# A change to a kernel

A Trainium2 kernel in raw Bass. Each change is traced through the code before it is run; then its result is given, and at the end why.

## The inputs

From the reference program:

~~~python
kernel_name = 'mk_adaln_ffn_d2_seqx_r8_3b3c16'
~~~

The reference program's inputs, by name, type and shape:

~~~text
x: float32 [32, 32, 256]
itok_B_0_7: int32 [32]
L0_cond_weights: float32 [8, 32, 32]
L0_ffn_Wr: float32 [8, 256]
L0_ffn_Wg: float32 [8, 176, 256]
L0_ffn_Wu: float32 [8, 176, 256]
L0_ffn_Wd: float32 [8, 256, 176]
L1_cond_Wg: float32 [256, 1024]
L1_cond_Wu: float32 [256, 1024]
L1_cond_Wd: float32 [1024, 256]
L1_cond_Ag: float32 [8, 256, 16]
L1_cond_Bg: float32 [8, 16, 1024]
L1_cond_Au: float32 [8, 256, 16]
L1_cond_Bu: float32 [8, 16, 1024]
L1_cond_Ad: float32 [8, 1024, 16]
L1_cond_Bd: float32 [8, 16, 256]
L1_ffn_router_w: float32 [16, 256]
L1_ffn_w_gate: float32 [16, 256, 176]
L1_ffn_w_up: float32 [16, 256, 176]
L1_ffn_w_down: float32 [16, 176, 256]
L1_ffn_sh_gate: float32 [256, 704]
L1_ffn_sh_up: float32 [256, 704]
L1_ffn_sh_down: float32 [704, 256]
L1_ffn_sh_gate_w: float32 [256, 1]
~~~

## The kernel

This version passes the check below. Parts that the changes do not touch are left out, as marked.

~~~python
from contextlib import ExitStack
import numpy as np
import concourse.bass as bass
from concourse import mybir
F32 = mybir.dt.float32
F32R = mybir.dt.float32r
BF16 = mybir.dt.bfloat16
I32 = mybir.dt.int32
U32 = mybir.dt.uint32
ALU = mybir.AluOpType
ACT = mybir.ActivationFunctionType
AX_X = mybir.AxisListType.X
P = 128
H = 256
KH = H // P
B, S = 32, 32
N = B * S
NT = N // P
HALF = N // 2
# ... lines 20 to 23 left out
E0, K0 = 8, 2
CAP = max(1, int(1.25 * (N * 2 / E0)))
ED = 2
ES = E0 - ED
# ... lines 28 to 32 left out
Q_COLS = Q_TILES + Q_TILES % 2
# ... lines 34 to 39 left out
L0, COND, SH = 0, 1, 2
STAGES = (L0, COND, SH)
NC = {L0: ED + 1, COND: I_COND // P, SH: -(-I_SH // P)}
C0 = {st: sum(NC[o] for o in STAGES if o < st) for st in STAGES}
SLOT_TILES = N * K1 // P + E1 - 1
# ... lines 45 to 48 left out
GU_N = 2 * I_EXP
SLOT_COLS = SLOT_TILES + SLOT_TILES % 2
ROUTE_N = 2 * SLOT_COLS
NA = 4
OH_HALF = K1 // 2
ON_PE = 5
LATE = (2, 3, 0, 1)
# ... lines 56 to 60 left out
REST_AT = P // 2
Q_PART = P, P, REST_AT + I_REST
Q_KW = sum(Q_PART)
Q_GU, Q_DN = KH * Q_KW, 2 * H
DENSE_W = 2 * KH * P + H
# ... lines 66 to 69 left out
SM_BD = SM_A + KH * 2 * P
SM_SPLIT = SM_BD + H
# ... lines 72 to 95 left out
def build(nc, d):
    with ExitStack() as ctx:
        def sb(name, shape, dt=F32):
            return ctx.enter_context(nc.sbuf_tensor(name, shape, dt))
        def sem(name):
            return ctx.enter_context(nc.semaphore(name))
# ... lines 102 to 108 left out
        def sb_under(name, shape, dt):
            with nc.sbuf_tensor(name, shape, dt) as store:
                return store
        w1_raw = sb_under("w1_raw", [P, E1 * GU_N], F32)
# ... lines 113 to 121 left out
        w1_dn = sb("w1_dn", [P, E1 * 2 * H])
        def carve(store, sizes):
            at, parts_of = 0, []
            for n in sizes:
# ... lines 126 to 132 stand in the diff
        wsel8 = wsel8.rearrange("p (t d j) -> p t d j", t=NT, d=S)
        wblk = wblk.rearrange("p (t b d) -> p t b d", t=NT, b=BG)
        comb_b = [comb_b0, comb_b1]
        x_tok, la = carve(w1_dn[:, X_TOK_AT:], [NT * H, 2 * N])
        la_hi, small_hi, la_lo = carve(lora_store, [2 * N, SM_SPLIT, 2 * N])
        small_lo = lora_store[:, E1 * 2 * H - SM_SPLIT:]
        x_tok = x_tok.rearrange("p (t h) -> p t h", t=NT)
        la = la.rearrange("p (j n) -> p j n", j=2)
# ... lines 141 to 146 stand in the diff
        routers = sb("routers", [P, R_N])
        wsub = sb("wsub", [P, SUBJ, S])
        xT = sb("xT", [P, KH, N])
        in_hi1 = E1 * GU_N - K1 * NT * E1 - KH * N
        act_f, r_kept = carve(w1_hi1_f[:, in_hi1:], [KH * N, K1 * NT * E1])
        act_f = act_f.rearrange("p (k n) -> p k n", k=KH)
        r_kept = r_kept.rearrange("p (k t e) -> p k t e", k=K1, t=NT)
# ... lines 154 to 162 left out
        q_hA, q_hC = (q_hA0, q_hA1), (q_hC0, q_hC1)
# ... lines 164 to 168 left out
        r_max = sb("r_max", [P, NT])
        r_lg_ex = sb("r_lg_ex", [P, 2 * NT * (E1 + 1 + K1)])
        r_lg, r_ex = (v.rearrange("p (t e) -> p t e", t=NT) for v in carve(r_lg_ex, [NT * (E1 + 1 + K1)] * 2))
        r_w = sb("r_w", [P, NT, K1])
        r_logit = sb("r_logit", [P, NT, LOGIT1])
        r_sum = sb("r_sum", [P, NT])
        r_rec = sb("r_rec", [P, NT])
        r_choose = sb("r_choose", [P, H])
        r_gate, r_top, r_idx = (v.rearrange("p (t e) -> p t e", t=NT) for v in carve(r_choose, [NT * E1, NT * 8, NT * 8]))
        r_idx = r_idx.bitcast(U32)
        r_idf = sb("r_idf", [P, NT, 8])
        r_oh = sb("r_oh", [P, K1, NT, E1])
        r_ohb = sb("r_ohb", [P, K0, NT, E0], BF16)
        comb = sb("comb", [P, NT, ED])
# ... lines 183 to 209 left out
        get = sb("get", [P, SLOT_TILES], I32)
# ... lines 211 to 215 left out
        hid = [sb(f"hid{i}", [P, HALF]) for i in range(2)]
        hid_parts = sb_under("hid_parts", [P, 4 * HALF], F32)
        hid_hi = [sb(f"hid_hi{i}", [P, HALF], F32R) for i in range(2)]
        hid_lo = [sb(f"hid_lo{i}", [P, HALF], F32R) for i in range(2)]
# ... lines 220 to 253 left out
        Y = [[bank(f"y{m}{s}") for s in range(2)] for m in range(KH)]
        GU = [[bank(f"gu{s}{j}") for j in range(2)] for s in range(2)]
        HA = GU[1]
        logit_ps, rank_ps, slot0_ps = GU[1][0], GU[1][1], Y[1][1][:, 0:2 * Q_COLS]
# ... lines 258 to 266 left out
        gu_ps = [GU[0][i][:, 0:GU_N] for i in range(2)]
        hidT_ps = [GU[1][0][0:HALF_I, i * H:(i + 1) * H] for i in range(2)]
        out_ps = [Y[0][i][:, 0:H] for i in range(2)]
# ... lines 270 to 279 stand in the diff
        q_wa, q_wp, q_sum, s_y0 = sem("q_first_weighted_act"), sem("q_first_weighted_pool"), sem("q_rows_summed"), sem("y0_done")
        s_w1 = [sem(f"w1_split_landed{k}") for k in range(W1_PIECES)]
        s_w1d, s_gu1h, s_gu1l = sem("w1_down_landed"), sem("w1_hi1_ready"), sem("w1_lo1_ready")
# ... lines 283 to 297 left out
        s_whi, s_whd = sem("w_hi_ready"), sem("w_hi_down_ready")
        s_wg, s_w = sem("w_gate_up_split"), sem("w_split")
        s_small = sem("small_split")
        s_g, s_u, s_d = sem("gate_done"), sem("up_done"), sem("down_done")
        s_silu, s_prod, s_h = sem("silu_done"), sem("prod_done"), sem("hid_done")
        s_hh, s_hl = sem("hid_hi_done"), sem("hid_lo_done")
# ... lines 304 to 309 left out
        s_logit, s_lgc, s_rlg, s_exp = sem("logits_done"), sem("logits_read"), sem("shifted_ready"), sem("exp_done")
        s_oh, s_rank = sem("onehot_ready"), sem("rank_done")
        s_cmb, s_sprd, s_sprS = sem("comb_ready"), sem("comb_spread"), sem("comb_spread_sbuf")
# ... lines 313 to 326 left out
        def half(s):
            return slice(s * HALF, (s + 1) * HALF)
        def w_of(c):
# ... lines 330 to 335 stand in the diff
        def out_pair(q):
            return q_out2[q % 4]
        def out_shared(p):
# ... lines 339 to 359 left out
        def rows(tail):
            return slice(SH_TAIL if tail else 0, P)
# ... lines 362 to 370 left out
        def wait_pos(eng, s, v):
            if not isinstance(v, int) or v > 0:
                eng.wait_ge(s, v)
        @block.sync
        def _(sp):
# ... lines 376 to 384 left out
            def raw_first(st):
                for c in range(C0[st], C0[st] + 2):
                    raw(st, c, c % 2)
            raw_first(L0)
            sp.dma_start(idx_i[:], d["idx"].broadcast_to([P, B])).then_inc(s_in["idx"], 16)
            sp.dma_start(cst[:], d["cst"]).then_inc(s_in["cst"], 16)
# ... lines 391 to 397 stand in the diff
                    sp.wait_ge(q_get, 1)
                elif q > 2:
                    sp.wait_ge(q_dn2, q - 2)
                sp.dma_start(q_dn[q % 3], d["w0s"][q, :, Q_GU:]).then_inc(q_dw[q % 3], 16)
# ... lines 402 to 405 left out
            sp.wait_ge(s_zero, 1)
            sp.dma_start(d["y_k"][0:N * K0].rearrange("(p r) h -> p r h", p=P),
                         zeros.unsqueeze(1).broadcast_to([P, N * K0 // P, H])).then_inc(s_cleared, 16)
            sp.wait_ge(s_x0c, 4)
            sp.dma_start(d["x2"].rearrange("(t p) h -> p t h", p=P), x_rows).then_inc(s_x0, 16)
            sp.dma_start(small, d["small"]).then_inc(s_in["small"], 16)
            sp.dma_start(xT[:], d["xT"]).then_inc(s_in["xT"], 16)
            raw(COND, C0[COND], C0[COND] % 2)
# ... lines 414 to 420 stand in the diff
            for t in range(NT):
                sp.dma_start(q_y[t], d["y_k"][0:N * K0].rearrange("(n k) h -> n k h", k=K0)[t * P:(t + 1) * P]
                             ).then_inc(s_fin[t], 16)
            raw(COND, C0[COND] + 1, (C0[COND] + 1) % 2)
            sp.wait_ge(s_h, 2 * NC[L0])
            sp.wait_ge(s_y0, 2)
            def w1_piece(k):
                n = W1_EXP * GU_N
                sp.dma_start(w1_raw[:, k * n:(k + 1) * n], d["w1_gu"][:, k * n:(k + 1) * n]).then_inc(s_w1[k], 16)
# ... lines 430 to 454 left out
            for w in (tail_cols, dn_cols(SH)):
                sp.dma_start(w_raw[par][:, w], d["w"][SH][c - C0[SH], :, w]).then_inc(s_raw[par], 16)
# ... lines 457 to 466 left out
        def _(pool):
            nc.gpsimd.memset(zeros, 0.0).then_inc(s_zero, 1)
            pool.wait_ge(s_in["wsub"], 16)
            pool.wait_ge(s_soh, 1)
            select_subject(nc.gpsimd, slice(NT // 2, NT)).then_inc(s_ws8, 1)
            def low(st, c, par):
                for rounded, split, w in ((s_whi, s_wg, gu_cols(st)), (s_whd, s_w, dn_cols(st))):
                    pool.wait_ge(rounded, c + 1)
                    nc.gpsimd.tensor_tensor(w_lo[par][:, w], w_raw[par][:, w], w_hi[par][:, w].bitcast(F32),
                                            ALU.subtract).then_inc(split, 1)
            low(L0, 0, 0)
            low(L0, 1, 1)
            pool.wait_ge(s_in["cst1"], 16)
            nc.gpsimd.tensor_copy(row_e[:], cst1[:, CT_ROW:CT_ROW + P].unsqueeze(2).broadcast_to([P, P, NT])).then_inc(s_ct, 1)
# ... lines 481 to 493 stand in the diff
                if i >= Q_XG:
                    pool.wait_ge(q_turn, 1)
                nc.gpsimd.indirect_dma_start(q_xg[j], None, d["x2"], bass.IndirectOffsetOnAxis(ap=get[:, i:i + 1], axis=0)
                                             ).then_inc(q_in[q], 16)
            def scatter0(i, rows):
# ... lines 499 to 501 left out
            pool.wait_ge(q_get, 1)
            for i in range(Q_TILES):
                gather0(i)
            pool.wait_ge(s_cleared, 16)
# ... lines 506 to 514 left out
            pool.wait_ge(s_in["small"], 16)
            nc.gpsimd.tensor_copy(small_hi[:], small).then_inc(s_small, 1)
            pool.wait_ge(s_small, 1)
            nc.gpsimd.tensor_tensor(small_lo[:], small, small_hi[:].bitcast(F32),
                                    ALU.subtract).then_inc(s_small, 1)
            for t in range(1, NT, 2):
                pool.wait_ge(s_fin[t], 16)
                nc.gpsimd.tensor_scalar(q_y[t][:, 0], q_y[t][:, 0], r_w[:, t, 0:1], None, ALU.mult).then_inc(q_wp, 1)
            def w1_low(q):
                pool.wait_ge(s_w1h, q + 1)
                w = split_cols(q)
                nc.gpsimd.tensor_tensor(w1_lo[:, w], w1_raw[:, w], w1_hi[:, w].bitcast(F32),
                                        ALU.subtract).then_inc(s_w1l, 1)
            def gu1_low(q):
                pool.wait_ge(s_gu1h, q + 1)
                w = split_cols(q)
                nc.gpsimd.tensor_tensor(w1_lo1[:, w], w1_raw1[:, w], w1_hi1[:, w].bitcast(F32),
                                        ALU.subtract).then_inc(s_gu1l, 1)
# ... lines 533 to 560 left out
                step(i, i % RING)
        @block.scalar
        def _(act):
            A = nc.scalar
            def round_gate_up(st, c, par):
                act.wait_ge(s_raw[par], 8 * (c - par) + 16)
                wait_pos(act, s_d if st == COND else s_u, 2 * c - 2)
                w = gu_cols(st)
                A.activation(w_hi[par][:, w], w_raw[par][:, w], ACT.Copy).then_inc(s_whi, 1)
            def round_down(st, c, par):
                wait_pos(act, s_d, 2 * c - 2)
                w = dn_cols(st)
                A.activation(w_hi[par][:, w], w_raw[par][:, w], ACT.Copy).then_inc(s_whd, 1)
# ... lines 574 to 576 left out
            def silu_of(st, n, s, tail=False):
                act.wait_ge(*((s_u, n + 1) if tail else (s_g, n + 1)))
                wait_pos(act, s_prod, n - 1)
                gate = pair(st, n, s)[s if tail else 0][0:SH_TAIL if tail else P]
                A.activation(silu[s][rows(tail)], gate, ACT.Silu).then_inc(s_silu, 1)
            def hid_high(st, n, s, tail=False):
                if st == L0:
# ... lines 584 to 592 stand in the diff
                        silu_of(st, 2 * c + s, s)
                        hid_high(st, 2 * c + s, s)
                        if s == (nxt == COND):
# ... lines 596 to 603 left out
            for s in range(2):
                act.wait_ge(s_xc, s + 1)
                for m in range(KH):
                    A.activation(act_f[:, m, half(s)], Y[m][s][:], ACT.Copy).then_inc(s_actf, 1)
            for s in range(2):
                for m in range(KH):
# ... lines 610 to 616 stand in the diff
            def q_round(q):
                act.wait_ge(q_rw[q % 2], 16 * (q // 2 + 1))
                if q >= 2:
                    act.wait_ge(q_gu, 3 * (q - 1))
                A.activation(q_hi[q % 2][:, 0:Q_GU], q_raw[q % 2][:, 0:Q_GU], ACT.Copy).then_inc(q_whi, 1)
            def q_turned(q):
                hi = q_xe[q % 2][0]
                act.wait_ge(q_turn, q + 1)
                if q % 2:
                    A.activation(hi[:, :, OWN:CAP], q_two, ACT.Copy).then_inc(q_xh, 1)
                else:
                    A.activation(hi[:, :, 0:2 * P], q_two, ACT.Copy)
                    A.activation(hi[:, :, 2 * P:CAP], q_one[:, :, 0:OWN], ACT.Copy)
                    A.activation(q_xe[1][0][:, :, 0:OWN], q_one[:, :, OWN:P], ACT.Copy).then_inc(q_xh, 1)
            def q_silu(q):
                act.wait_ge(q_gu, 3 * q + 1)
                if q:
                    act.wait_ge(q_hid, 2 * q)
                A.activation(q_siluA, q_gu_ps[0], ACT.Silu).then_inc(q_act, 1)
                act.wait_ge(q_gu, 3 * q + 3)
                A.activation(q_siluC[REST_AT:REST_AT + I_REST], q_gu_ps[2][0:I_REST], ACT.Silu).then_inc(q_act, 1)
            def q_rows(q):
                act.wait_ge(q_dn2, q + 1)
                if q >= 4:
                    act.wait_ge(q_st[(q - 4) // 2], 16 * PAIR_TILES)
                A.activation(out_pair(q), q_out2_ps[:], ACT.Copy).then_inc(q_o2, 1)
            def first_weighted(t):
                act.wait_ge(s_fin[t], 16)
# ... lines 645 to 679 stand in the diff
            round_weights(COND, C0[COND], C0[COND] % 2)
            for s in range(2):
                for m in range(KH):
                    act.wait_ge(s_x1, s * KH + m + 1)
                    A.activation(act_hi[:, m, half(s)], xT[:, m, half(s)], ACT.Copy).then_inc(s_acth, 1)
            for s in range(2):
                for j in range(2):
                    act.wait_ge(s_lam, 2 * s + j + 1)
                    A.activation(la_hi[:, j, half(s)], la[:, j, half(s)], ACT.Copy).then_inc(s_lah, 1)
            def w1_high(q):
                act.wait_ge(s_w1[q], W1_BEFORE[q] + 32)
                w = split_cols(q)
                A.activation(w1_hi[:, w], w1_raw[:, w], ACT.Copy).then_inc(s_w1h, 1)
            def gu1_high(w):
                A.activation(w1_hi1[:, w], w1_raw1[:, w], ACT.Copy).then_inc(s_gu1h, 1)
# ... lines 695 to 700 left out
            for s in range(2):
                act.wait_ge(s_lam, 4 + s + 1)
                A.activation(la_hi[:, 0, half(s)], la[:, 0, half(s)], ACT.Copy).then_inc(s_lah, 1)
            for s in range(2):
                act.wait_ge(s_bd, s + 1)
                for m in range(KH):
                    A.activation(act_f[:, m, half(s)], Y[m][s][:], ACT.Copy).then_inc(s_actf, 1)
            c = C0[SH]
            def turned(b):
                act.wait_ge(s_x2t, b + 1)
                A.activation(x_tok[:, 2 * b:2 * b + 2].rearrange("p t h -> p (t h)"), turn_ps[:],
                             ACT.Copy).then_inc(s_x2c, 1)
# ... lines 713 to 771 left out
            for u in LATE:
                s, tail = u % 2, u >= 2
# ... lines 774 to 780 left out
            for t in range(ON_PE, NT):
                for k in range(K1):
                    A.activation(diag(t, k), cst[:, CS_ID:CS_ID + P], ACT.Copy, scale=r_w[:, t, k:k + 1]).then_inc(s_diag, 1)
        @block.vector
        def _(dve):
            count = [0]
            def chain(ins):
                count[0] += 1
                ins.then_inc(s_chain, 1)
                dve.wait_ge(s_chain, count[0])
# ... lines 791 to 795 left out
            V.tensor_tensor(subj_oh[:], cst0[:, CI_IOTA:CI_IOTA + SUBJ].unsqueeze(1).broadcast_to([P, NT, SUBJ]),
                            idx_t[:].unsqueeze(2).broadcast_to([P, NT, SUBJ]), ALU.is_equal).then_inc(s_soh, 1)
            dve.wait_ge(s_soh, 1)
            dve.wait_ge(s_in["wsub"], 16)
            for q in range(4):
# ... lines 801 to 807 left out
                V.tensor_tensor(wblk[:, t], wsel[:, t].unsqueeze(2).broadcast_to(dim),
                                blkm.unsqueeze(1).unsqueeze(3).broadcast_to(dim), ALU.mult).then_inc(s_blk, 1)
# ... lines 810 to 815 left out
            def act_low(base, src):
                for s in range(2):
                    for m in range(KH):
# ... lines 819 to 844 stand in the diff
                                       r_idf[:, :, k].unsqueeze(2).broadcast_to([P, NT, ne]), ALU.is_equal)
            def product(st, n, s, out, tail=False):
                dve.wait_ge(s_u, n + 1)
                dve.wait_ge(s_silu, n + 1)
                up = pair(st, n, s)[s if tail else 1]
                V.tensor_tensor(out[rows(tail)], silu[s][rows(tail)], up[rows(tail)], ALU.mult).then_inc(s_prod, 1)
            def weigh(c, s):
                n = 2 * c + s
                dve.wait_ge(s_prod, n + 1)
                if c < ED:
# ... lines 855 to 870 stand in the diff
                hid_low(n, s, tail)
            def units(st, first):
# ... lines 873 to 883 stand in the diff
            for k in range(K0):
                ins = V.scalar_tensor_tensor(out=r_kept[:, k, :, 0:E0], in0=rank[:, k], scalar=float(CAP),
                                             in1=r_ohb[:, k], op0=ALU.is_le, op1=ALU.mult)
            chain(ins)
# ... lines 888 to 890 left out
            for k in range(K0):
                ins = V.tensor_tensor(at_slot[:, k], rank[:, k, :, ED:E0], off, ALU.add)
            ins.then_inc(s_rkr, 1)
            dve.wait_ge(s_rkr, 1)
            for k in range(K0):
                ins = V.tensor_tensor(at_slot[:, k], at_slot[:, k], r_kept[:, k, :, ED:E0], ALU.mult)
            chain(ins)
            for k in range(K0):
                ins = V.reduce_sum(slot_k[:, k], at_slot[:, k], axis=AX_X)
# ... lines 900 to 905 left out
            dim = [P, Q_COLS, K0, NT]
            V.tensor_tensor(oh_row0, row_e[:].unsqueeze(2).broadcast_to([P, P, K0, NT]),
                            place[:, 0, 0:K0].unsqueeze(1).broadcast_to([P, P, K0, NT]), ALU.is_equal)
            chain(V.tensor_tensor(oh_tile0, tile_e[:, 0:Q_COLS].unsqueeze(2).broadcast_to(dim),
                                  place[:, 1, 0:K0].unsqueeze(1).broadcast_to(dim), ALU.is_equal))
# ... lines 911 to 923 stand in the diff
            chain(V.reduce_sum(got[:, rows0], slot0_ps.rearrange("p (j c) -> p c j", j=2)[:, rows0], axis=AX_X))
            chain(V.tensor_scalar(get_i[:, rows0], got[:, rows0], -1.0, 0.0, ALU.add, ALU.max))
            V.tensor_scalar(get[:, rows0], get_i[:, rows0], N - 1, None, ALU.bitwise_and).then_inc(q_get, 1)
            chain(V.scalar_tensor_tensor(out=empty[:, rows0], in0=got[:, rows0], scalar=0.0,
                                         in1=cst1[:, CT_DUMP0:CT_DUMP0 + Q_TILES], op0=ALU.is_equal, op1=ALU.mult))
            chain(V.tensor_scalar(choice[:, rows0], get_i[:, rows0], N.bit_length() - 1, None, ALU.arith_shift_right))
            dve.wait_ge(q_get, 1)
# ... lines 931 to 936 stand in the diff
                if q % 2:
                    V.tensor_tensor(lo[:, :, OWN:CAP], q_two, hi[:, :, OWN:CAP], ALU.subtract).then_inc(q_xl, 1)
                else:
                    V.tensor_tensor(lo[:, :, 0:2 * P], q_two, hi[:, :, 0:2 * P], ALU.subtract)
                    V.tensor_tensor(lo[:, :, 2 * P:CAP], q_one[:, :, 0:OWN], hi[:, :, 2 * P:CAP], ALU.subtract)
                    V.tensor_tensor(q_xe[1][1][:, :, 0:OWN], q_one[:, :, OWN:P], q_xe[1][0][:, :, 0:OWN].bitcast(F32),
                                    ALU.subtract).then_inc(q_xl, 1)
            def q_hidden(q):
                rest = slice(REST_AT, REST_AT + I_REST)
                dve.wait_ge(q_act, 2 * q + 1)
                dve.wait_ge(q_gu, 3 * q + 2)
                if q >= 2:
                    dve.wait_ge(q_dn2, q - 1)
                V.tensor_tensor(q_hA[q % 2][:, expert_cols(q)], q_siluA, q_gu_ps[1], ALU.mult).then_inc(q_hid, 1)
                dve.wait_ge(q_act, 2 * q + 2)
                V.tensor_tensor(q_hC[q % 2][rest, expert_cols(q)], q_siluC[rest], q_gu_ps[2][rest], ALU.mult).then_inc(q_hid, 1)
            def q_shared(p):
                dve.wait_ge(q_dn1, p + 1)
                if p >= 2:
                    dve.wait_ge(q_st[p - 2], 16 * PAIR_TILES)
                V.tensor_copy(out_shared(p), q_out1_ps).then_inc(q_o1, 1)
            def q_weights_low(q):
                dve.wait_ge(q_whi, q + 1)
# ... lines 960 to 968 stand in the diff
                    q_turned_low(q + 1)
                if q and q % 2 == 0:
                    q_shared(q // 2 - 1)
                if q + 2 < ES:
                    q_weights_low(q + 2)
                if q < 2:
                    for s in range(2):
# ... lines 976 to 993 stand in the diff
                V.scalar_tensor_tensor(out=q_y[t][:, 0], in0=q_y[t][:, 1], scalar=r_w[:, t, 1:2], in1=q_y[t][:, 0],
                                       op0=ALU.mult, op1=ALU.add).then_inc(q_sum, 1)
            dve.wait_ge(s_in["xT"], 16)
            for s in range(2):
                dve.wait_ge(s_y0, s + 1)
                for m in range(KH):
                    V.tensor_tensor(xT[:, m, half(s)], xT[:, m, half(s)], Y[m][s][:], ALU.add).then_inc(s_x1, 1)
                for m in range(KH):
                    dve.wait_ge(s_acth, 4 + s * KH + m + 1)
                    V.tensor_tensor(act_lo[:, m, half(s)], xT[:, m, half(s)], act_hi[:, m, half(s)].bitcast(F32),
                                    ALU.subtract).then_inc(s_actl, 1)
            dve.wait_ge(s_cb16, 3)
            def keep_adapter(j, s, ps):
                mask = lmask[:, s * B // 2:(s + 1) * B // 2].unsqueeze(2).broadcast_to([P, B // 2, S])
                V.tensor_tensor(la[:, j, half(s)].rearrange("p (b t) -> p b t", t=S),
                                ps[:].rearrange("p (b t) -> p b t", t=S), mask, ALU.mult).then_inc(s_lam, 1)
            def lora_low(j, s, done):
                dve.wait_ge(s_lah, done)
                V.tensor_tensor(la_lo[:, j, half(s)], la[:, j, half(s)], la_hi[:, j, half(s)].bitcast(F32),
                                ALU.subtract).then_inc(s_lal, 1)
# ... lines 1014 to 1051 left out
            for t in range(NT):
                ins = V.max(r_top[:, t, :], r_logit[:, t, 0:E1])
            chain(ins)
            for t in range(NT):
                ins = V.max_index(r_idx[:, t, :], r_top[:, t, :], r_logit[:, t, 0:E1])
# ... lines 1057 to 1064 left out
            peak = r_top[:, :, 0:1]
# ... lines 1066 to 1205 left out
            def late_product(u):
                n, tail = 2 * (c + NA) + LATE.index(u), u >= 2
# ... lines 1208 to 1244 left out
        def _(pe):
            T = nc.tensor
# ... lines 1247 to 1250 left out
            def parts(t, *ix):
                return tuple(a[ix] for a in t)
            ACTV, SMALL, LA = (act_hi, act_lo), (small_hi, small_lo), (la_hi, la_lo)
            A = slice(None)
# ... lines 1255 to 1272 left out
            def x_by_rows():
                pe.wait_ge(s_actf, 2 * KH)
                for t in range(NT):
                    last = T.matmul(row_ps[t // 2][:, t % 2 * H:(t % 2 + 1) * H], wblk[:, t].rearrange("p b d -> p (b d)"),
                                    x_tok[:, t], start=True, stop=True)
                    if t % 2:
                        last.then_inc(s_x0t, 1)
            def slots0():
                pe.wait_ge(s_oh0, 1)
                pe.wait_ge(s_x0c, 4)
                for k in range(K0):
                    for t in range(NT):
# ... lines 1285 to 1304 stand in the diff
                pe.wait_ge(q_in[q], 16 * len(tiles_of))
                for i, out in tiles_of:
                    for k in range(KH):
                        last = T.transpose(out[:, k], q_xg[i % Q_XG][:, k * P:(k + 1) * P], eye)
                last.then_inc(q_turn, 1)
            def q_gate_up(q):
# ... lines 1311 to 1317 stand in the diff
                    pe.wait_ge(s_prod, 4)
                at = 0
                for ps, n in zip(q_gu_ps, Q_PART):
                    for k in range(KH):
                        w = slice(k * Q_KW + at, k * Q_KW + at + n)
                        last = mm3(ps[0:n], (q_hi[b][:, w], q_lo[b][:, w]), [v[:, k] for v in q_xe[b]], k == 0, k == KH - 1)
                    last.then_inc(q_gu, 1)
                    at += n
            def q_down(q):
                b, of = q % 2, q_dn[q % 3]
                pe.wait_ge(q_hid, 2 * q + 2)
# ... lines 1329 to 1331 left out
                else:
                    pe.wait_ge(s_sprS, 4)
                if b == 0 and q:
                    pe.wait_ge(q_o1, q // 2)
                def product(ps, at, start, stop):
                    T.matmul(ps, q_hA[b][:, at:at + P], of[:, 0:H], start=start, stop=False)
                    return T.matmul(ps, q_hC[b][:, at:at + P], of[:, H:2 * H], start=False, stop=stop)
                if b:
                    product(q_out1_ps, 0, False, True).then_inc(q_dn1, 1)
# ... lines 1341 to 1344 left out
                last.then_inc(q_dn2, 1)
# ... lines 1346 to 1363 left out
            def gate_up(st, c, par, s, lora=False, between=None, tail=False):
                n, K = 2 * c + s, KIN[st]
                back = 2 if st == L0 or tail and s == 1 else 1
                if s == 0:
                    pe.wait_ge(s_wg, c + 1)
                if not (lora and s == 1):
                    wait_pos(pe, s_silu, n + 1 - back)
                    if st == L0 or between:
                        wait_pos(pe, s_prod, n + 1 - back)
                if tail:
                    for k in range(K):
                        last = mm3(GU[0][s][:], parts((w_hi[par], w_lo[par]), A, slice(k * P, (k + 1) * P)),
                                   parts(ACTV, A, k, half(s)), k == 0, k == K - 1)
                    last.then_inc(s_u, 1)
                    return
                for j, done in ((0, s_g), (1, s_u)):
                    if j and between:
                        between()
                    if j and st != L0 and not between and not (lora and s == 1):
                        wait_pos(pe, s_prod, n + 1 - back)
                    for k in range(K):
                        if k == KH and lora:
                            pe.wait_ge(s_lal, 2 * s + j + 1)
                        x = parts(ACTV, A, k, half(s)) if k < KH else parts(LA, A, j, half(s))
                        off = (j * K + k) * P
                        last = mm3(pair(st, n, s)[j][:], parts(w_of(c)[1:], A, slice(off, off + P)),
                                   x, k == 0, k == K - 1)
                    last.then_inc(done, 1)
            def down(st, c, par, s, start=False, stop=False, tail=False):
# ... lines 1393 to 1400 stand in the diff
                        pe.wait_ge(s_prod, 2 * C0[COND] + 2)
# ... lines 1402 to 1408 stand in the diff
            def middle(st, c, par, start=False, stop=False):
                gate_up(st, c, par, 0)
                down(st, c - 1, 1 - par, 1, start=start)
                gate_up(st, c, par, 1)
# ... lines 1413 to 1426 left out
            pe.wait_ge(s_actl, KH)
            gate_up(L0, 0, 0, 0)
            pe.wait_ge(s_actl, 2 * KH)
# ... lines 1430 to 1455 stand in the diff
            for s in range(2):
                for j in range(2):
                    for k in range(KH):
# ... lines 1459 to 1488 left out
            def spread_gate(s):
                pe.wait_ge(s_cmb, 2)
# ... lines 1491 to 1625 left out
            def late_gate_up(s):
# ... lines 1627 to 1630 left out
                for j, done in ((0, s_g), (1, s_u)):
                    for k in range(KH):
                        off = (j * KH + k) * P
                        ins = mm3(late_ps[s][j][:], parts((w_hi[k4 % 2], w_lo[k4 % 2]), A, slice(off, off + P)),
                                  parts(ACTV, A, k, half(s)), k == 0, k == KH - 1)
                    ins.then_inc(done, 1)
            def late_tail(s):
                k5 = c + NA + 1
                pe.wait_ge(s_wg, k5 + 1)
                for k in range(KH):
                    ins = mm3(late_ps[2 + s][0][:], parts((w_hi[k5 % 2], w_lo[k5 % 2]), A, slice(k * P, (k + 1) * P)),
                              parts(ACTV, A, k, half(s)), k == 0, k == KH - 1)
                ins.then_inc(s_u, 1)
            def late_down(q, s, tail):
                par, u = (c + q) % 2, 2 * (q - NA) + s
                pe.wait_ge(s_prod, 2 * (c + NA) + LATE.index(u) + 1)
                for t in range(NT // 2):
                    ins = T.matmul(Y[t // 2][s][:, (t % 2) * H:(t % 2 + 1) * H],
# ... lines 1649 to 1661 left out
            for t in range(ON_PE, NT):
                pe.wait_ge(s_diag, (t - ON_PE + 1) * K1)
                pe.wait_ge(s_fin[t], 32)
                for k in range(K1):
                    ins = T.matmul(sum_ps[t - ON_PE][:, 0:H], diag(t, k), y_in[t][:, k], start=k == 0, stop=k == K1 - 1)
# ... lines 1667 to 1675 left out
def kernel(**inputs):
# ... lines 1677 to 1711 left out
    small = np.concatenate([
        la.reshape(P, -1), lo_b(a["L1_cond_Bd"])], axis=1)
    routers = np.concatenate([
        on_partitions(a["L0_ffn_Wr"].T).reshape(P, -1),
        on_partitions(np.concatenate([a["L1_ffn_router_w"].T, a["L1_ffn_sh_gate_w"], np.zeros((H, 1), np.float32)],
                                     axis=1)).reshape(P, -1)], axis=1)
# ... lines 1718 to 1752 left out
~~~

## The check

Each version is built for the chip and then run in the instruction-level simulator with its race detector on. The run must end, and the outputs must be finite and agree with the reference within bounds. A version can fail by a data race, a semaphore race, a deadlock, NaN or inf, wrong values, a read of memory that it has not written, or a refusal by the build. The simulator fills memory that was never written with NaN and refuses most reads of bytes that still belong to an earlier tile. The race detector takes semaphore waits and drains, with what follows from them, as order. Queue order serves between TensorE's matmuls and transposes, except in the row-tile case below; on another engine it does not order a compute instruction's write after an earlier compute instruction's read, whatever the distance. It also counts as data races, when nothing orders them, two engines on one PSUM bank and 32-partition quadrant, reads included; two matmuls from different row tiles of one tiling mode into one bank and quadrant; and two Pool instructions in which different Q7 cores both read or both write the same 16 partitions, the cores being counted from each operand's start partition. A wait on an engine's compute instruction covers its earlier compute instructions. Most reads of SBUF or PSUM bytes last written under another tensor's name are refused, padding included.

## Change 1, to the kernel above

~~~diff
--- before.py
+++ after.py
@@ -126,7 +126,7 @@
                 parts_of.append(store[:, at:at + n])
                 at += n
             return parts_of
-        comb_b0, comb_b1, _, small = carve(w1_raw, [N, N, N, SM_SPLIT])
+        comb_b0, comb_b1, comb_b2, small = carve(w1_raw, [N, N, N, SM_SPLIT])
         wsel8, wblk, *prod, q_spare = carve(w1_raw1, [NT * S * SUBJ, NT * P] + [HALF] * 4 + [Q_DN])
         x_rows = wsel8.rearrange("p (t h) -> p t h", t=NT)
         q_spare_at = NT * S * SUBJ + NT * P + 4 * HALF
@@ -141,6 +141,7 @@
         w1_hi_f = sb_under("w1_hi_f", [P, E1 * GU_N], F32)
         w1_hi = sb("w1_hi", [P, E1 * GU_N], F32R)
         q_raw = carve(w1_hi_f, [DENSE_W] * 2)
+        rest_parts = w1_hi[:, DENSE_W:DENSE_W + HALF], w1_hi[:, 6 * DENSE_W:6 * DENSE_W + HALF]
         q_hi, q_lo = (carve(w1_hi[:, (2 + 2 * i) * DENSE_W:(4 + 2 * i) * DENSE_W], [DENSE_W] * 2) for i in range(2))
         q_dn = carve(w1_hi_f[:, 6 * DENSE_W:6 * DENSE_W + 2 * Q_DN], [Q_DN] * 2) + [q_spare]
         la_hi, la_lo = (v.rearrange("p (j n) -> p j n", j=2) for v in (la_hi, la_lo))
@@ -270,10 +271,10 @@
         s_in = {k: sem("in_" + k) for k in ("cst", "idx", "small", "wsub", "xtok0", "xtok1", "xT", "cst0", "cst1", "routers", "idx_t")}
         s_raw = [sem(f"raw_landed{i}") for i in range(2)]
         s_x0t, s_x0c, s_x0 = sem("x0_rows_done"), sem("x0_rows_in_sbuf"), sem("x0_in_dram")
-        s_zero, s_cleared, s_pad = sem("zeros_ready"), sem("choice_rows_cleared"), sem("pads_ready")
+        s_zero, s_cleared, s_cb2 = sem("zeros_ready"), sem("choice_rows_cleared"), sem("comb_of_rests_ready")
         s_rkr, s_oh0, s_slot0 = sem("rank_read"), sem("slot0_onehots"), sem("slots0_done")
         q_get, q_put = sem("get0_ready"), sem("put0_ready")
-        q_whi, q_wlo0, q_wlo = sem("q_w_hi_ready"), sem("q_w_lo_first_ready"), sem("q_w_lo_ready")
+        q_whi, q_wlo = sem("q_w_hi_ready"), sem("q_w_lo_ready")
         q_turn, q_xh, q_xl = sem("q_turned"), sem("q_turned_hi"), sem("q_turned_lo")
         q_gu, q_act, q_hid = sem("q_gate_up"), sem("q_silu"), sem("q_hid")
         q_dn2, q_dn1, q_o2, q_o1 = sem("q_down"), sem("q_down_shared"), sem("q_out_ready"), sem("q_out_shared_ready")
@@ -330,6 +331,12 @@
             return (q_raw[0], q_hi[0], q_lo[0]) if c == ED else (w_raw[c % 2], w_hi[c % 2], w_lo[c % 2])
         def dense_hid(n, s):
             return prod[n] if n < 2 * ED else hid[s]
+        def parts_of(c, s):
+            if c != ED:
+                return hid_hi[s], hid_lo[s]
+            return (q_hi[1][:, 0:HALF], q_lo[1][:, 0:HALF]) if s == 0 else rest_parts
+        def hid_place(n):
+            return {2 * ED - 1: 2 * ED, 2 * ED: 2 * ED - 1}.get(n, n)
         def expert_cols(q):
             at = q % 2 * OWN
             return slice(at, at + CAP)
@@ -391,7 +398,7 @@
             sp.dma_start(routers[:], d["routers"]).then_inc(s_in["routers"], 16)
             def q_gate_up(q):
                 if q >= 2:
-                    sp.wait_ge(q_wlo0 if q < 4 else q_wlo, q - 1 if q < 4 else q - 3)
+                    sp.wait_ge(q_wlo, q - 1)
                 sp.dma_start(q_raw[q % 2][:, 0:Q_GU], d["w0s"][q, :, 0:Q_GU]).then_inc(q_rw[q % 2], 16)
             def q_down(q):
                 if q == 2:
@@ -414,7 +421,7 @@
             for q in range(2, ES):
                 q_gate_up(q)
                 q_down(q)
-            sp.wait_ge(q_wlo, ES - 3)
+            sp.wait_ge(q_wlo, ES - 1)
             sp.dma_start(q_raw[0][:, 0:DENSE_W], d["w"][L0][ED]).then_inc(s_raw[0], 16)
             for p in range(ES // 2):
                 sp.wait_ge(q_st[p], 16 * PAIR_TILES)
@@ -481,13 +488,6 @@
             nc.gpsimd.tensor_copy(tile_e[:], cst1[:, CT_TILE:CT_TILE + SLOT_COLS].unsqueeze(2).broadcast_to([P, SLOT_COLS, NT])
                                   ).then_inc(s_ct, 1)
             nc.gpsimd.tensor_copy(planes[:].rearrange("p k t -> p (k t)"), cst1[:, CT_TOK:CT_TOK + NT * K1]).then_inc(s_ct, 1)
-            for q in range(2):
-                pool.wait_ge(q_whi, q + 1)
-                nc.gpsimd.tensor_tensor(q_lo[q][:, 0:Q_GU], q_raw[q][:, 0:Q_GU], q_hi[q][:, 0:Q_GU].bitcast(F32),
-                                        ALU.subtract).then_inc(q_wlo0, 1)
-            pool.wait_ge(s_x0t, 4)
-            for v in (*q_hA, *q_hC):
-                nc.gpsimd.memset(v, 0.0).then_inc(s_pad, 1)
             def gather0(i):
                 j = i % Q_XG
                 q = i // PAIR_TILES * 2 + (i % PAIR_TILES > SHARED_AT)
@@ -584,9 +584,13 @@
                     act.wait_ge(s_h, n + 1)
                 else:
                     act.wait_ge(s_prod, n + 1)
-                wait_pos(act, s_d, n - 1)
-                src = dense_hid(n, s) if st == L0 else hid[s]
-                A.activation(hid_hi[s][rows(tail)], src[rows(tail)], ACT.Copy).then_inc(s_hh, 1)
+                if st == L0 and n >= 2 * ED:
+                    act.wait_ge(q_gu, 3 * ES)
+                    act.wait_ge(q_dn2, ES - 2)
+                else:
+                    wait_pos(act, s_d, n - 1)
+                src, out = (dense_hid(n, s), parts_of(n // 2, s)[0]) if st == L0 else (hid[s], hid_hi[s])
+                A.activation(out[rows(tail)], src[rows(tail)], ACT.Copy).then_inc(s_hh, 1)
             def chunk_of(st, nxt=None):
                 def chunk(c, par):
                     for s in range(2):
@@ -610,7 +614,7 @@
                     act.wait_ge(s_actf, s * KH + m + 1)
                     A.activation(act_hi[:, m, half(s)], act_f[:, m, half(s)], ACT.Copy).then_inc(s_acth, 1)
             act.wait_ge(s_rlg, 1)
-            A.activation(r_ex[:, :, 0:E0], r_lg[:, :, 0:E0], ACT.Exp).then_inc(s_exp, 1)
+            A.activation(r_ex[:, :, 0:E0 + K0], r_lg[:, :, 0:E0 + K0], ACT.Exp).then_inc(s_exp, 1)
             for b in range(4):
                 act.wait_ge(s_x0t, b + 1)
                 A.activation(x_rows[:, 2 * b:2 * b + 2].rearrange("p t h -> p (t h)"), row_ps[b][:], ACT.Copy).then_inc(s_x0c, 1)
@@ -645,35 +649,41 @@
                 A.activation(q_y[t][:, 0], q_y[t][:, 0], ACT.Copy, scale=r_w[:, t, 0:1]).then_inc(q_wa, 1)
             for q in range(2):
                 q_round(q)
-            for n in range(3):
-                silu_of(L0, n, n % 2)
-            for c in range(ED):
+            def spread(c):
                 for s in range(2):
                     act.wait_ge(s_sprd, 2 * c + s + 1)
-                    A.activation(comb_b[c][:, half(s)], Y[c][s][:], ACT.Copy).then_inc(s_sprS, 1)
+                    A.activation(comb_b[c][:, half(s)], Y[1][s][:], ACT.Copy).then_inc(s_sprS, 1)
+            def comb_of_rests(e):
+                of = slice(e * REST_AT, (e + 1) * REST_AT)
+                act.wait_ge(s_sprS, 2 * e + 2)
+                A.activation(comb_b2[of], comb_b[e][of], ACT.Copy).then_inc(s_cb2, 1)
+            for n in range(4):
+                silu_of(L0, n, n % 2)
             q_turned(0)
-            silu_of(L0, 3, 1)
+            spread(0)
             for q in range(ES):
                 q_silu(q)
                 if q + 1 < ES:
                     q_turned(q + 1)
-                if q:
+                if q == 0:
+                    spread(1)
+                else:
                     q_rows(q - 1)
+                    if q <= ED:
+                        comb_of_rests(q - 1)
                 if q + 2 < ES:
                     q_round(q + 2)
                 if 2 <= q < 4:
                     hid_high(L0, q - 2, q - 2)
-            q_rows(ES - 1)
             _, hi, _ = w_of(ED)
             act.wait_ge(s_raw[0], 32)
             act.wait_ge(q_gu, 3 * (ES - 1))
             for w, rounded in ((gu_cols(L0), s_whi), (dn_cols(L0), s_whd)):
                 A.activation(hi[:, w], q_raw[0][:, w], ACT.Copy).then_inc(rounded, 1)
-            for s in range(2):
+            q_rows(ES - 1)
+            for s in range(2):
+                silu_of(L0, 4 + s, s)
                 hid_high(L0, 2 + s, s)
-            for s in range(2):
-                silu_of(L0, 4 + s, s)
-            for s in range(2):
                 hid_high(L0, 4 + s, s)
             for t in range(0, NT, 2):
                 first_weighted(t)
@@ -819,26 +829,6 @@
                         dve.wait_ge(s_acth, base + s * KH + m + 1)
                         V.tensor_tensor(act_lo[:, m, half(s)], src(m, s), act_hi[:, m, half(s)].bitcast(F32),
                                         ALU.subtract).then_inc(s_actl, 1)
-            def shift(lg, ne):
-                chain(V.reduce_max(r_max[:], lg, axis=AX_X))
-                return V.tensor_tensor(r_lg[:, :, 0:ne], lg, r_max[:].unsqueeze(2).broadcast_to([P, NT, ne]),
-                                       ALU.subtract)
-            def softmax(ne, j):
-                dve.wait_ge(s_exp, j)
-                chain(V.reduce_sum(r_sum[:], r_ex[:, :, 0:ne], axis=AX_X))
-                chain(V.reciprocal(r_rec[:], r_sum[:]))
-                chain(V.tensor_tensor(r_gate[:, :, 0:ne], r_ex[:, :, 0:ne],
-                                      r_rec[:].unsqueeze(2).broadcast_to([P, NT, ne]), ALU.mult))
-            def top(ne, between=None):
-                for t in range(NT):
-                    ins = V.max(r_top[:, t, :], r_gate[:, t, 0:ne])
-                chain(ins)
-                if between:
-                    between()
-                for t in range(NT):
-                    ins = V.max_index(r_idx[:, t, :], r_top[:, t, :], r_gate[:, t, 0:ne])
-                chain(ins)
-                chain(V.tensor_copy(r_idf[:], r_idx[:]))
             def onehot(out, ne, k):
                 iota = cst0[:, CI_IOTA:CI_IOTA + ne].unsqueeze(1).broadcast_to([P, NT, ne])
                 return V.tensor_tensor(out[:, k, :, 0:ne], iota,
@@ -855,16 +845,15 @@
                     dve.wait_ge(s_sprS, n + 1)
                     V.tensor_tensor(prod[n], prod[n], comb_b[c][:, half(s)], ALU.mult).then_inc(s_h, 1)
                     return
-                for e in range(ED):
-                    of = slice(e * REST_AT, (e + 1) * REST_AT)
-                    ins = V.tensor_tensor(hid[s][of], prod[s][of], comb_b[e][of, half(s)], ALU.mult)
-                ins.then_inc(s_h, 1)
+                dve.wait_ge(s_cb2, ED)
+                V.tensor_tensor(hid[s][:], prod[s][:], comb_b2[:, half(s)], ALU.mult).then_inc(s_h, 1)
             def hid_low(n, s, tail=False):
-                dve.wait_ge(s_hh, n + 1)
-                wait_pos(dve, s_d, n - 1)
+                dve.wait_ge(s_hh, hid_place(n) + 1)
+                if n // 2 != ED:
+                    wait_pos(dve, s_d, n - 1)
                 src = dense_hid(n, s)
-                V.tensor_tensor(hid_lo[s][rows(tail)], src[rows(tail)], hid_hi[s][rows(tail)].bitcast(F32),
-                                ALU.subtract).then_inc(s_hl, 1)
+                hi, lo = parts_of(n // 2, s)
+                V.tensor_tensor(lo[rows(tail)], src[rows(tail)], hi[rows(tail)].bitcast(F32), ALU.subtract).then_inc(s_hl, 1)
             def unit(st, c, par, s, tail=False):
                 n = 2 * c + s
                 product(st, n, s, hid[s], tail)
@@ -873,11 +862,20 @@
                 run_chunks(st, first, NC[st], lambda c, par: [unit(st, c, par, s) for s in range(2)])
             act_low(0, lambda m, s: act_f[:, m, half(s)])
             dve.wait_ge(s_logit, 1)
-            shift(logit_ps[:, 0:NT * E0].rearrange("p (t e) -> p t e", t=NT), E0).then_inc(s_rlg, 1)
-            softmax(E0, 1)
-            top(E0)
+            chain(V.tensor_copy(r_gate[:, :, 0:E0], logit_ps[:, 0:NT * E0].rearrange("p (t e) -> p t e", t=NT)))
+            for t in range(NT):
+                ins = V.max(r_top[:, t, :], r_gate[:, t, 0:E0])
+            chain(ins)
+            for t in range(NT):
+                ins = V.max_index(r_idx[:, t, :], r_top[:, t, :], r_gate[:, t, 0:E0])
+            chain(ins)
+            chain(V.tensor_copy(r_idf[:], r_idx[:]))
             onehot(r_ohb, E0, 0)
             onehot(r_ohb, E0, 1).then_inc(s_oh, 1)
+            peak = r_top[:, :, 0:1]
+            V.tensor_tensor(r_lg[:, :, 0:E0], r_gate[:, :, 0:E0], peak.broadcast_to([P, NT, E0]), ALU.subtract)
+            V.tensor_tensor(r_lg[:, :, E0:E0 + K0], r_top[:, :, 0:K0], peak.broadcast_to([P, NT, K0]),
+                            ALU.subtract).then_inc(s_rlg, 1)
             dve.wait_ge(s_oh, 1)
             dve.wait_ge(s_rank, 1)
             rank = rank_ps[:, 0:K0 * NT * E0].rearrange("p (k t e) -> p k t e", k=K0, t=NT)
@@ -911,13 +909,6 @@
             V.tensor_scalar(oh_val0[:, 0], oh_tile0, cst1[:, CT_P1:CT_P1 + 1], None, ALU.mult)
             V.tensor_tensor(oh_val0[:, 1], oh_tile0, planes[:, 0:K0].unsqueeze(1).broadcast_to(dim), ALU.mult).then_inc(s_oh0, 1)
             product(L0, 0, 0, prod[0])
-            for k in range(K0):
-                ins = V.tensor_tensor(r_oh[:, k, :, 0:E0], r_kept[:, k, :, 0:E0],
-                                      r_top[:, :, k].unsqueeze(2).broadcast_to([P, NT, E0]), ALU.mult)
-            chain(ins)
-            V.tensor_tensor(comb[:], r_oh[:, 0, :, 0:ED], r_oh[:, 1, :, 0:ED], ALU.add).then_inc(s_cmb, 1)
-            for k in range(K0):
-                V.reduce_sum(r_w[:, :, k], r_oh[:, k, :, ED:E0], axis=AX_X)
             product(L0, 1, 1, prod[1])
             rows0 = slice(0, Q_TILES)
             dve.wait_ge(s_slot0, 1)
@@ -931,6 +922,18 @@
             chain(V.scalar_tensor_tensor(out=y_row[:, rows0], in0=get[:, rows0], scalar=float(K0), in1=choice[:, rows0],
                                          op0=ALU.mult, op1=ALU.add))
             V.tensor_tensor(put[:, rows0], y_row[:, rows0], empty[:, rows0], ALU.add).then_inc(q_put, 1)
+            dve.wait_ge(s_exp, 1)
+            chain(V.reduce_sum(r_sum[:], r_ex[:, :, 0:E0], axis=AX_X))
+            chain(V.reciprocal(r_rec[:], r_sum[:]))
+            chain(V.tensor_tensor(r_w[:, :, K0:2 * K0], r_ex[:, :, E0:E0 + K0], r_rec[:].unsqueeze(2).broadcast_to([P, NT, K0]),
+                                  ALU.mult))
+            for k in range(K0):
+                ins = V.tensor_tensor(r_oh[:, k, :, 0:E0], r_kept[:, k, :, 0:E0],
+                                      r_w[:, :, K0 + k].unsqueeze(2).broadcast_to([P, NT, E0]), ALU.mult)
+            chain(ins)
+            V.tensor_tensor(comb[:], r_oh[:, 0, :, 0:ED], r_oh[:, 1, :, 0:ED], ALU.add).then_inc(s_cmb, 1)
+            for k in range(K0):
+                V.reduce_sum(r_w[:, :, k], r_oh[:, k, :, ED:E0], axis=AX_X)
             def q_turned_low(q):
                 hi, lo = (v.bitcast(F32) if i == 0 else v for i, v in enumerate(q_xe[q % 2]))
                 dve.wait_ge(q_xh, q + 1)
@@ -960,9 +963,14 @@
                 V.tensor_tensor(q_lo[q % 2][:, 0:Q_GU], q_raw[q % 2][:, 0:Q_GU], q_hi[q % 2][:, 0:Q_GU].bitcast(F32),
                                 ALU.subtract).then_inc(q_wlo, 1)
             product(L0, 2, 0, prod[2])
+            for q in range(2):
+                q_weights_low(q)
+            dve.wait_ge(s_x0t, 4)
+            for v in (*q_hA, *q_hC):
+                ins = V.memset(v, 0.0)
+            chain(ins)
+            product(L0, 3, 1, prod[3])
             q_turned_low(0)
-            product(L0, 3, 1, prod[3])
-            dve.wait_ge(s_pad, 4)
             for q in range(ES):
                 q_hidden(q)
                 if q + 1 < ES:
@@ -976,18 +984,16 @@
                         weigh(q, s)
                 elif q < 4:
                     hid_low(q - 2, q - 2)
-            q_shared(ES // 2 - 1)
             raw, hi, lo = w_of(ED)
             for w, rounded, split in ((gu_cols(L0), s_whi, s_wg), (dn_cols(L0), s_whd, s_w)):
                 dve.wait_ge(rounded, ED + 1)
                 V.tensor_tensor(lo[:, w], raw[:, w], hi[:, w].bitcast(F32), ALU.subtract).then_inc(split, 1)
-            for s in range(2):
-                hid_low(2 + s, s)
+            q_shared(ES // 2 - 1)
             dve.wait_ge(s_cleared, 16)
             for s in range(2):
                 product(L0, 4 + s, s, prod[s])
                 weigh(ED, s)
-            for s in range(2):
+                hid_low(2 + s, s)
                 hid_low(4 + s, s)
             for t in range(NT):
                 dve.wait_ge(*((q_wp, t // 2 + 1) if t % 2 else (q_wa, t // 2 + 1)))
@@ -1285,20 +1291,19 @@
                         last = T.matmul(slot0_ps, oh_row0[:, :, k, t], oh_val0[:, :, :, k, t], start=k == 0 and t == 0,
                                         stop=k == K0 - 1 and t == NT - 1)
                 last.then_inc(s_slot0, 1)
-            def comb_spread():
+            def comb_spread(c):
                 pe.wait_ge(s_cmb, 1)
-                for c in range(ED):
+                pe.wait_ge(q_get, 1)
+                if True:
                     for s in range(2):
-                        if c and s:
-                            pe.wait_ge(q_get, 1)
+                        if c:
+                            pe.wait_ge(s_sprS, s + 1)
                         for t in range(NT // 2):
-                            last = T.matmul(Y[c][s][:, t * P:(t + 1) * P],
+                            last = T.matmul(Y[1][s][:, t * P:(t + 1) * P],
                                             comb[:, s * NT // 2 + t, c:c + 1].broadcast_to([P, P]), eye, start=True, stop=True)
                         last.then_inc(s_sprd, 1)
             def q_turn_in(q):
                 p, at = q // 2 * PAIR_TILES, q % 2 * (SHARED_AT + 1)
-                if q == 0:
-                    pe.wait_ge(s_sprS, 2)
                 tiles_of = [(p + at + n, q_two[:, :, n * P:(n + 1) * P]) for n in range(2)]
                 if not at:
                     tiles_of.append((p + SHARED_AT, q_one))
@@ -1311,7 +1316,7 @@
                 b = q % 2
                 pe.wait_ge(q_xh, q + 1)
                 pe.wait_ge(q_xl, q + 1)
-                pe.wait_ge(q_wlo0 if q < 2 else q_wlo, q + 1 if q < 2 else q - 1)
+                pe.wait_ge(q_wlo, q + 1)
                 if q:
                     pe.wait_ge(q_hid, 2 * q)
                 else:
@@ -1393,8 +1398,8 @@
                 n = 2 * c + s
                 if s == 0:
                     pe.wait_ge(s_w, c + 1)
-                pe.wait_ge(s_hh, n + 1)
-                pe.wait_ge(s_hl, n + 1)
+                pe.wait_ge(s_hh, hid_place(n) + 1)
+                pe.wait_ge(s_hl, hid_place(n) + 1)
                 order = (KH, 0, 1) if stop and st == COND else range(MOUT[st])
                 for m in order:
                     if start and m == KH:
@@ -1402,7 +1407,7 @@
                     off = (2 * KIN[st] + m) * P
                     closed = stop and (st != COND or m == KH)
                     last = mm3((Y[m][s] if m < KH else HA[s])[:], parts(w_of(c)[1:], rows(tail), slice(off, off + P)),
-                               parts((hid_hi[s], hid_lo[s]), rows(tail)), start, closed)
+                               parts(parts_of(c, s), rows(tail)), start, closed)
                     if stop and m == KH:
                         last.then_inc(s_ha, 1)
                 last.then_inc(s_d, 1)
@@ -1430,26 +1435,28 @@
             pe.wait_ge(s_rlg, 1)
             gate_up(L0, 0, 0, 1, between=lambda: pe.wait_ge(s_rkr, 1))
             slots0()
-            gate_up(L0, 1, 1, 0)
-            comb_spread()
+            for s in range(2):
+                gate_up(L0, 1, 1, s)
             q_turn_in(0)
-            gate_up(L0, 1, 1, 1)
+            comb_spread(0)
             for q in range(ES):
                 q_gate_up(q)
                 if q + 1 < ES:
                     q_turn_in(q + 1)
-                if q:
+                if q == 0:
+                    comb_spread(1)
+                else:
                     q_down(q - 1)
             q_down(ES - 1)
+            pe.wait_ge(q_hid, 2 * ES)
+            gate_up(L0, ED, 0, 0)
             pe.wait_ge(q_o1, ES // 2)
             pe.wait_ge(q_o2, ES)
-            pe.wait_ge(q_hid, 2 * ES)
             for s in range(2):
                 down(L0, 0, 0, s, start=True)
-            for s in range(2):
-                gate_up(L0, ED, 0, s)
-            for c in range(1, ED + 1):
-                for s in range(2):
+            gate_up(L0, ED, 0, 1)
+            for s in range(2):
+                for c in range(1, ED + 1):
                     down(L0, c, c % 2, s)
             add_rows()
             pe.wait_ge(s_small, 2)
~~~

### Trace

**Step 1. Hunks in order.**
- `carve(w1_raw, ...)`: the third N-wide area is now named `comb_b2`.
- `rest_parts`: two HALF-wide views of `w1_hi`, at DENSE_W and at 6*DENSE_W.
- Semaphores: `s_pad` and `q_wlo0` go, `s_cb2` comes.
- `parts_of` and `hid_place`: new places for the hi/lo parts of chunk ED, and a swap of 3 and 4.
- SP: loads wait on `q_wlo`, q - 1 and ES - 1.
- Pool: first low weights and pad memsets removed.
- ACT: `hid_high` gets new waits and outputs, the exp is wider, and spreads, `comb_of_rests`, silus and the tail are reordered.
- DVE: softmax comes after top-k, with new `r_lg`, `r_ex`, `r_w` columns. `weigh(ED)` uses `comb_b2`, and memsets and low weights move here. The tail is interleaved.
- PE: `comb_spread(c)` uses only Y[1], a wait leaves `q_turn_in`, `down` uses `hid_place`, and the L0 tail is reordered.

**Step 2. Constants.** H=256 and KH=2, so DENSE_W = 512+256 = 768. HALF=512, ED=2, ES=6. NC[L0]=3, so C0[COND]=3. L0 units are n=0..5.

**Step 3. comb_b2.** Is every partition written before it is read? ACT writes partitions 0:64 from `comb_b[0]` after `s_sprS` 2, and 64:128 from `comb_b[1]` after 4, each raising `s_cb2`. DVE waits `s_cb2, ED` = 2. Later `w1_piece` DMAs into `w1_raw` come after `s_h` 6, which follows both reads. Both sides use the `w1_raw` name.

**Step 4. Router.** `r_gate` is copied and chained, then `max` and `max_index` are chained, and `r_idf` is chained. Two writes to `r_lg` (10 columns) precede `s_rlg`, whose increment sits on the last. ACT exponentiates 10 columns. DVE waits `s_exp` 1 before summing the first 8. The `r_w` columns 2:4 need K1 of at least 4, and K1's line is left out. The gate is exp(top-peak)/sum, the same softmax value. `s_cmb` comes after the chained `r_oh`.

**Step 5. Removed Pool work.** Low weights now increment `q_wlo` once per q, on DVE. SP for q=2 waits 1, which covers q_raw[0]. For q=5 it waits 4, covering q=3. The ED load waits 5, covering q=4. PE waits q+1. The memsets of `q_hA`/`q_hC` are chained after `s_x0t` 4, before `q_hidden(0)` on the same engine.

**Step 6. Spread and deadlock.** PE `comb_spread(0)` waits `s_cmb` and `q_get`. DVE reaches both after product 1, and PE has finished unit 1 by then. ACT drains each half, and c=1 waits `s_sprS` 1 then 2. DVE's `q_weights_low(0..1)` need `q_whi`, which ACT gives in `q_round` before the silus. `q_gate_up(0)` waits `s_prod` 4; product 3 precedes `q_turned_low(0)`. No cycle forms. `q_two` is turned without the old `s_sprS` wait; its bank definition is left out, but the spread no longer uses Y[0].

**Step 7. New hi/lo places.** For n=4 the parts are q_hi[1] and q_lo[1]; for n=5, the bytes of q_raw[1] and q_dn[0]. ACT waits `q_gu` 18 (all gate-up matmuls done, so `q_wlo` 6 was met) and `q_dn2` 4 (q_down(3), the last user of q_dn[0]). DVE's low writes follow through `s_hh`. Those waits close reuse of these bytes, and both parts are written and read under `w1_hi`.

**Step 8. Order of s_hh and s_hl.** ACT tail: silu 4, hid_high(2), hid_high(4), silu 5, hid_high(3), hid_high(5). The increments are n = 0,1,2,4,3,5. `hid_place` gives 3→4 and 4→3, so waits of 5 for n=3 and 4 for n=4 match. DVE has the same order. The moved `gate_up(L0, ED, 0, 0)` needs `s_silu` 3 and `s_prod` 3, long met. ACT's silu 4 then has its `s_g` 5, and hid_high(2) its `s_d` 1 from down(0). It progresses.

**Step 9. Order of s_d.** PE now runs
`for s in range(2): for c in range(1, ED + 1): down(L0, c, c % 2, s)`.
The `s_d` increments are 1: n=0, 2: n=1, 3: n=2, 4: n=4, 5: n=3, 6: n=5. Before, n=3 was fourth. Which waits on `s_d` assume the old order? For hidden parts, n=6 waits 5 and n=7 waits 6. hid_hi[1] was last read by n=3, the fifth, so 6 covers it. hid_hi[0] was last read by n=2, the third. Those hold.

**Step 10. Weight buffers.** After `first_weighted`, ACT runs `round_weights(COND, C0[COND], C0[COND] % 2)`: c=3, par=1. `round_gate_up` does `wait_pos(act, s_d if st == COND else s_u, 2 * c - 2)`, i.e. `s_d >= 4`, then writes `w_hi[1]`. Who last reads `w_hi[1]`? `w_of(1)` is w_raw[1], w_hi[1], w_lo[1], so the c=1 downs, n=2 and n=3, read it at `off = (2 * KIN[st] + m) * P`, columns 512:768. Down n=3 is the fifth increment, and `s_d >= 4` is met once n=4 is done.

**Step 11. Do the bytes overlap?** COND gate-up takes LA operands when `k == KH`, so K is at least 3, and up weights reach (3+2)*128+128 = 768. The COND rounding must therefore fill 512:768 of w_hi[1], exactly what down n=3 reads. `gu_cols` itself is left out, but the matmul offsets fix what it must cover. `round_down` has the same bound of 4. Pool's `low` into w_lo[1] inherits only the `s_whi`/`s_whd` order.

**Step 12. Does another wait close it?** The preceding ACT waits are `s_h` 6, `q_gu` 18, `q_dn2` 4, `s_fin[t]` and `s_raw[1]` 32. `s_fin` follows the SP waits on `q_st`, which concern expert stores. raw(COND, 3, 1) is issued on SP before the loads for q=2..5, on which down n=3 depends, so it cannot carry that order. hid_high(3) and hid_high(5) precede the down n=3 read or are unrelated to its end. The body of `round_weights` is left out; the printed bodies it calls carry only the bound of 4. Nothing orders the ACT write after PE's read of n=3. The Trainium skill's architecture page says engines run in parallel and synchronize only through semaphores, so the conflict stands.

**Step 13. Weighing.** The swap was carried into `s_hh` and `s_hl` by `hid_place`, but the count 2c-2 on `s_d` for COND chunk 3 now leaves down n=3 uncovered. The detector works from waits, so timing does not hide it. No earlier failure was found. The forecast is a data race on `w_hi[1]` between ACT's rounding of the first COND chunk and TensorE's down matmuls of chunk 1, second half.

Verdict before the run: it fails with a data race (chance of passing: 10 in 100).

### Result

The version failed with a data race.

~~~text
RaceCondition: Single-core race (core 0)
WRITE(w_hi1) without proper synchronization with prior op READ(w_hi1) which is PE instruction #360, but this WRITE is only synchronized with PE instructions through #358.
Prior Instruction I-3162 :  PE Matmult out=[dt.float32@y01_set:[[512, 128], [1, 512]]] in=[dt.float32r@hid_lo1_set:[[512, 128], [1, 512]], dt.float32r@w_hi1_set+512:[[1152, 128], [1, 128]]] start_tensor_calc=False stop_tensor_calc=False tile_size=(128, 128) tile_position=(0, 0) 
Current Instruction I-920 : ACT Activation wait:S[down_done]>=4 out=[dt.float32r@w_hi1_set:[[1152, 128], [1, 768]]] in=[dt.float32@w_raw1_set:[[1152, 128], [1, 768]], 0, 1, 0] func=ActivationFunctionType.Copy  update:S[w_hi_ready]++1
~~~

## Trying a fix

Step 10 found it: the ACT line's `S[down_done]>=4` is the `2 * c - 2` of c = 3, while PE #360, reading `w_hi1_set+512` with `hid_lo1_set`, belongs to down n=3, now fifth. Both rounding functions need 5 for that chunk; the changed order can stay.

~~~diff
--- before.py
+++ after.py
@@ -565,9 +565,9 @@
             def round_gate_up(st, c, par):
                 act.wait_ge(s_raw[par], 8 * (c - par) + 16)
-                wait_pos(act, s_d if st == COND else s_u, 2 * c - 2)
+                wait_pos(act, s_d if st == COND else s_u, 2 * c - 2 + (c == C0[COND]))
                 w = gu_cols(st)
                 A.activation(w_hi[par][:, w], w_raw[par][:, w], ACT.Copy).then_inc(s_whi, 1)
             def round_down(st, c, par):
-                wait_pos(act, s_d, 2 * c - 2)
+                wait_pos(act, s_d, 2 * c - 2 + (c == C0[COND]))
                 w = dn_cols(st)
                 A.activation(w_hi[par][:, w], w_raw[par][:, w], ACT.Copy).then_inc(s_whd, 1)
~~~

At 5, `s_d` covers n = 0, 1, 2, 4 and 3, hence every chunk 1 read of `w_hi[1]`; Pool's low part follows through `s_whi` and `s_whd`. No cycle arises, since ACT has issued `hid_high` for n=3 and n=5 before this wait. Chunk 4 keeps 6, which the end of the dense stage supplies. A left-out wait that assumes the old order, or a race later in the run, is the remaining risk. Chance of passing: 85 in 100.

The patched version passed the check.

The run confirms that a bound of 5 closes the race without a deadlock or a second fault; the patched version was not run on a chip. It cures the fault: the rounding gives up only its overlap with down n=3. "Both rounding functions need 5" claims too much. The message shows `round_gate_up` writing columns 0 to 767, which hold all that down n=3 reads (512 to 767). The COND down matmuls read from `2 * KIN[st] * P`, at least 768, so `round_down` most likely writes none of those columns, though `dn_cols` is left out. If, as is also likely, it follows `round_gate_up` on ACT, it inherits the wait anyway.

## Why change 1 failed

A count on a semaphore that only one engine's compute instructions raise proves only the increments up to it in the order in which they are issued, whatever number the unit carries. That follows from the code's `then_inc` order, and the message bears it out. Before the change the downs were issued as n = 0 to 5, so `2 * c - 2` = 4 covered n=3. Engines synchronize only through semaphores, so a chip could overwrite weights still being read.

The trace in hindsight. The forecast was right, by the right cause. Steps 9 and 10 decided it, and both hold. Step 11 inferred `gu_cols` from matmul offsets, and the message's `[1, 768]` confirms it. Step 12 rested on the left-out body of `round_weights`; the message settles that no unseen wait ordered the write. Step 4's need for K1 of at least 4 and step 6's unseen bank of `q_two` are borne out by the patched version, which keeps both and passes.

To carry over. When a change reorders the instructions that increment one counting semaphore, recompute every wait on that semaphore, on every engine and in later phases too, from which increment now belongs to the instruction that the wait must cover, here the last reader of the buffer.
